# A change to a kernel

A Trainium2 kernel in Tile for eight cores. Each change is traced through the code before it is run; then its result is given, and at the end why.

## The inputs

From the reference program:

~~~python
kernel_name = 'mk_decoder_postln_d1_seqx_r4_303fdc'
~~~

The reference program's inputs, by name, type and shape, before any split over the cores:

~~~text
x: bfloat16 [32, 256, 256]
ctx_1024: bfloat16 [32, 256, 256]
L0_attn_Wq: bfloat16 [256, 256]
L0_attn_Wf: bfloat16 [256, 256]
L0_attn_Wi: bfloat16 [256, 256]
L0_attn_g_weight: bfloat16 [256]
L0_attn_Wo: bfloat16 [256, 256]
L0_xattn_w_kv: bfloat16 [256, 2048]
L0_xattn_w_q: bfloat16 [256, 1024]
L0_xattn_w_out1: bfloat16 [1024, 256]
L0_xattn_w_out2: bfloat16 [256, 256]
L0_xattn_gamma: bfloat16 [256]
L0_ffn_gate_w: bfloat16 [256, 8]
L0_ffn_gate_b: bfloat16 [8]
L0_ffn_w1: bfloat16 [8, 256, 512]
L0_ffn_b1: bfloat16 [8, 512]
L0_ffn_w2: bfloat16 [8, 512, 256]
L0_ffn_b2: bfloat16 [8, 256]
~~~

## The kernel

This version passes the check below.

~~~python
import contextlib
import numpy as np
from concourse import mybir
BF = mybir.dt.bfloat16
F32 = mybir.dt.float32
U16 = mybir.dt.uint16
A = mybir.ActivationFunctionType
OP = mybir.AluOpType
X = mybir.AxisListType.X
C_Q = 0.5 * 32 ** -0.5
LN_EPS = 1e-5
def input_shard_spec():
    s = (("core_a", "core_b", "hbm"), None, None)
    return {"x": s, "ctx_1024": s}
def level_masks():
    s = np.arange(32)[:, None]
    t = np.arange(32)[None, :]
    def lev(h):
        return (s // (2 * h) == t // (2 * h)) & ((s // h) % 2 == 0) & ((t // h) % 2 == 1)
    ms = [s == t, lev(1), lev(2), lev(4) | lev(8) | lev(16)]
    return np.tile(np.stack(ms, axis=1).astype(np.uint16), (4, 1, 1))
def kernel(tc, ins, outs):
    nc = tc.nc
    V, S, G, T = nc.vector, nc.scalar, nc.gpsimd, nc.tensor
    out = outs[0]
    with contextlib.ExitStack() as es:
        cst = es.enter_context(tc.sbuf_pool(name="cst", bufs=1))
        wk = es.enter_context(tc.sbuf_pool(name="wk", bufs=2))
        sm = es.enter_context(tc.sbuf_pool(name="sm", bufs=4))
        ps = es.enter_context(tc.psum_pool(name="ps", bufs=1))
        glst = contextlib.ExitStack()
        gl = glst.enter_context(tc.sbuf_pool(name="gl", bufs=1))
        NB = {"g": 4, "s": 2, "o": 2}
        def bank(tag, shape, dt=F32):
            return ps.tile(shape, dt, name="p" + tag, tag="p" + tag, bufs=NB[tag])
        def merge(*streams):
            live = [[0.0, i, g] for i, g in enumerate(streams)]
            while live:
                live.sort(key=lambda u: (u[0], u[1]))
                try:
                    live[0][0] = next(live[0][2])
                except StopIteration:
                    live.pop(0)
        xt = cst.tile([128, 8, 256], BF, name="xt", tag="xt")
        ct = cst.tile([128, 8, 256], BF, name="ct", tag="ct")
        wq1 = cst.tile([128, 2, 256], BF, name="wq1")
        wf1 = cst.tile([128, 2, 256], BF, name="wf1")
        wi1 = cst.tile([128, 2, 256], BF, name="wi1")
        wo1 = cst.tile([128, 2, 256], BF, name="wo1")
        wkv = gl.tile([128, 2, 2048], BF, name="wkv")
        wq2 = cst.tile([128, 2, 1024], BF, name="wq2")
        wu1 = cst.tile([128, 8, 256], BF, name="wu1")
        wu2 = cst.tile([128, 2, 256], BF, name="wu2")
        w1 = cst.tile([128, 8, 2, 512], BF, name="w1")
        w2 = cst.tile([128, 8, 4, 256], BF, name="w2")
        gw = cst.tile([128, 2], BF, name="gw")
        gam = cst.tile([128, 256], BF, name="gam")
        gtw = cst.tile([128, 2, 8], BF, name="gtw")
        gtb = cst.tile([128, 8], BF, name="gtb")
        b1r = cst.tile([32, 128], BF, name="b1r")
        b2r = cst.tile([8, 256], BF, name="b2r")
        mask = cst.tile([128, 4, 32], U16, name="mask")
        mt = nc.inline_tensor(level_masks().reshape(128, 128), name="lmask")
        def wload(eng, t, n):
            eng.dma_start(out=t[:], in_=ins[n].rearrange("(k p) n -> p k n", p=128))
        xs = ins["x"].rearrange("b (i p) d -> p (b i) d", p=128)
        nc.sync.dma_start(out=xt[:, 0:4], in_=xs[:, 0:4])
        wload(nc.scalar, wf1, "L0_attn_Wf")
        wload(nc.scalar, wq1, "L0_attn_Wq")
        wload(nc.sync, wi1, "L0_attn_Wi")
        nc.sync.dma_start(out=mask[:].rearrange("p a b -> p (a b)"), in_=mt[:])
        cs = ins["ctx_1024"].rearrange("b (i p) d -> p (b i) d", p=128)
        nc.sync.dma_start(out=ct[:, 0:4], in_=cs[:, 0:4])
        wload(nc.sync, wkv, "L0_xattn_w_kv")
        nc.sync.dma_start(out=ct[:, 4:8], in_=cs[:, 4:8])
        wload(nc.sync, wo1, "L0_attn_Wo")
        nc.sync.dma_start(out=gw[:], in_=ins["L0_attn_g_weight"].rearrange("(k p) -> p k", p=128))
        nc.sync.dma_start(out=xt[:, 4:8], in_=xs[:, 4:8])
        wload(nc.sync, wq2, "L0_xattn_w_q")
        wload(nc.sync, wu1, "L0_xattn_w_out1")
        wload(nc.sync, wu2, "L0_xattn_w_out2")
        nc.sync.dma_start(out=gam[:], in_=ins["L0_xattn_gamma"][:].partition_broadcast(128))
        wload(nc.sync, gtw, "L0_ffn_gate_w")
        nc.sync.dma_start(out=gtb[:], in_=ins["L0_ffn_gate_b"][:].partition_broadcast(128))
        nc.sync.dma_start(out=b1r[:], in_=ins["L0_ffn_b1"].rearrange("e (m p) -> (e m) p", p=128))
        nc.sync.dma_start(out=b2r[:], in_=ins["L0_ffn_b2"][:, :])
        for e in range(8):
            nc.sync.dma_start(out=w1[:, e], in_=ins["L0_ffn_w1"][e].rearrange("(k p) n -> p k n", p=128))
            nc.sync.dma_start(out=w2[:, e], in_=ins["L0_ffn_w2"][e].rearrange("(k p) n -> p k n", p=128))
        ident = cst.tile([128, 128], BF, name="ident")
        G.memset(ident[:], 0.0)
        G.affine_select(out=ident[:], in_=ident[:], compare_op=OP.not_equal, fill=1.0, base=0, pattern=[[-1, 128]], channel_multiplier=1)
        ones = cst.tile([128, 1], BF, name="ones")
        G.memset(ones[:], 1.0)
        mhalf = cst.tile([128, 8], F32, name="mhalf")
        G.memset(mhalf[:], -0.5)
        tie = cst.tile([128, 8], F32, name="tie")
        for e in range(8):
            G.memset(tie[:, e:e + 1], -e * 2.0 ** -22)
        V2 = [cst.tile([128, 4, 16, 65], BF, name=f"V2{g}") for g in range(2)]
        for g in range(2):
            G.memset(V2[g][:, :, :, 64:65], 1.0)
        kT = [cst.tile([128, 8, 512], BF, name=f"kT{g}") for g in range(2)]
        ATf = gl.tile([128, 4, 8, 128], BF, name="ATf")
        gwf = cst.tile([128, 2], F32, name="gwf")
        wo1g = cst.tile([128, 2, 256], BF, name="wo1g")
        b1c = cst.tile([128, 32], F32, name="b1c")
        def late_consts():
            V.tensor_copy(gwf[:], gw[:])
            for k in range(2):
                V.tensor_scalar(wo1g[:, k], wo1[:, k], gwf[:, k:k + 1], None, OP.mult)
            pb = bank("o", [128, 32], BF)
            T.transpose(pb[:], b1r[:], ident[0:32, 0:32])
            V.tensor_copy(b1c[:], pb[:])
        def rstd_of(dst, src, n):
            G.tensor_tensor(dst, src, mhalf[:, 0:n], OP.pow)
        def transposed(tag, src, dst, tt0, ntt, eng=None):
            pt = bank(tag, [128, 2, ntt * 128], BF)
            for cb in range(2):
                for i in range(ntt):
                    T.transpose(pt[:, cb, i * 128:(i + 1) * 128], src[:, tt0 + i, cb * 128:(cb + 1) * 128], ident[:])
            V.tensor_copy(dst, pt[:])
        x1 = cst.tile([128, 8, 256], BF, name="x1")
        x2 = cst.tile([128, 8, 256], BF, name="x2", tag="xt")
        mine = cst.tile([128, 8, 256], BF, name="mine", tag="ct")
        def layernorm_to(dst, y, tag, n=4):
            mv = sm.tile([128, n, 2], F32, name="mv", tag="mv" + tag)
            for i in range(n):
                st = sm.tile([128, 6], F32, name="st", tag="st" + tag)
                V.bn_stats(st[:], y(i))
                V.bn_aggr(mv[:, i], st[:])
            ve = sm.tile([128, n], F32, name="ve", tag="ve" + tag)
            V.tensor_scalar(ve[:], mv[:, :, 1], LN_EPS, None, OP.add)
            rs = sm.tile([128, n], F32, name="rs", tag="rs" + tag)
            rstd_of(rs[:], ve[:], n)
            for i in range(n):
                V.tensor_scalar(dst(i), y(i), mv[:, i, 0:1], rs[:, i:i + 1], OP.subtract, OP.mult)
        def kv_proj(g):
            cT = wk.tile([128, 2, 512], BF, name="cT", tag="xT", bufs=3)
            transposed("o", ct, cT[:], g * 4, 4)
            for hp in range(8):
                p = bank("s", [128, 512])
                for k in range(2):
                    T.matmul(p[:], wkv[:, k, hp * 128:(hp + 1) * 128], cT[:, k], start=k == 0, stop=k == 1)
                S.copy(kT[g][:, hp], p[:])
                yield (hp + 1) / 16
            for tt in range(4):
                for n in range(2):
                    p = bank("s", [128, 8, 64])
                    for k in range(2):
                        T.matmul(p[:].rearrange("p a b -> p (a b)"), cT[:, k, tt * 128:(tt + 1) * 128],
                                 wkv[:, k, 1024 + n * 512:1024 + (n + 1) * 512], start=k == 0, stop=k == 1)
                    S.copy(V2[g][:, tt, n * 8:(n + 1) * 8, 0:64], p[:])
                    yield (9 + tt * 2 + n) / 16
        def gla(g):
            N = 22
            xT = wk.tile([128, 2, 512], BF, name="xT", tag="xT", bufs=3)
            transposed("o", xt, xT[:], g * 4, 4)
            Q = gl.tile([128, 2, 512], BF, name="Q", tag="Q", bufs=2)
            K = gl.tile([128, 2, 512], BF, name="K", tag="K", bufs=2)
            a = gl.tile([128, 2, 512], F32, name="a", tag="a")
            v = gl.tile([128, 4, 256], BF, name="v", tag="v", bufs=2)
            for hf in range(2):
                p = bank("g", [128, 512])
                for k in range(2):
                    T.matmul(p[:], wf1[:, k, hf * 128:(hf + 1) * 128], xT[:, k], start=k == 0, stop=k == 1)
                th = gl.tile([128, 512], F32, name="th", tag="th", bufs=2)
                S.activation(th[:], p[:], A.Tanh, scale=0.5)
                G.tensor_scalar(a[:, hf], th[:], 0.5, 0.5, OP.mult, OP.add)
                V.tensor_scalar(K[:, hf], th[:], -0.5, 0.5, OP.mult, OP.add)
                p = bank("g", [128, 512])
                for k in range(2):
                    T.matmul(p[:], wq1[:, k, hf * 128:(hf + 1) * 128], xT[:, k], start=k == 0, stop=k == 1)
                tq = gl.tile([128, 512], F32, name="tq", tag="th", bufs=2)
                S.activation(tq[:], p[:], A.Tanh, scale=0.5)
                V.scalar_tensor_tensor(Q[:, hf], tq[:], 1.0, p[:], OP.add, OP.mult)
                yield (1 + hf) / N
            for t2 in range(2):
                p = bank("o", [128, 2, 256])
                for j in range(2):
                    tt = t2 * 2 + j
                    for k in range(2):
                        T.matmul(p[:, j], xT[:, k, tt * 128:(tt + 1) * 128], wi1[:, k], start=k == 0, stop=k == 1)
                S.copy(v[:, t2 * 2:t2 * 2 + 2], p[:])
            yield 3 / N
            AT32 = gl.tile([128, 4, 8, 32], BF, name="AT32", tag="AT32", bufs=2)
            G.memset(AT32[:], 0.0)
            if g == 0:
                G.memset(ATf[:], 0.0)
            def idx(b, hf, i):
                return (b * 2 + hf) * 2 + i
            BHI = [(b, hf, i) for b in range(2) for hf in range(2) for i in range(2)]
            def pairs(p, hd, h):
                r = slice(hd * 32, hd * 32 + 32)
                for b, hf, i in BHI:
                    for c in range(4):
                        t0 = b * 256 + i * 128 + c * 32
                        if h <= 4:
                            blocks = [(32, 0, 32)]
                        else:
                            blocks = [(j * 2 * h + h, j * 2 * h + h, j * 2 * h + 2 * h) for j in range(32 // (2 * h))]
                        for m, ta, tb in blocks:
                            T.matmul(p[c * 32:c * 32 + m, idx(b, hf, i), ta:tb], K[r, hf, t0:t0 + m], Q[r, hf, t0 + ta:t0 + tb],
                                     start=True, stop=True, tile_position=(hd * 32, c * 32))
            def put(p, hd, li):
                V.copy_predicated(AT32[:, hd], mask[:, li].unsqueeze(1).to_broadcast([128, 8, 32]), p[:])
            def update(h, Ah):
                n = 512 // (2 * h)
                Qv = Q[:].rearrange("p f (n two h) -> p f n two h", two=2, h=h)
                Kv = K[:].rearrange("p f (n two h) -> p f n two h", two=2, h=h)
                Av = Ah.rearrange("p f (n two) -> p f n two", two=2)
                for hf in range(2):
                    V.tensor_tensor(Qv[:, hf, :, 1], Qv[:, hf, :, 1], Av[:, hf, :, 0].unsqueeze(2).to_broadcast([128, n, h]), OP.mult)
                    G.tensor_tensor(Kv[:, hf, :, 0], Kv[:, hf, :, 0], Av[:, hf, :, 1].unsqueeze(2).to_broadcast([128, n, h]), OP.mult)
                if h == 64:
                    return None
                A2 = gl.tile([128, 2, n], F32, name="A2", tag=f"A{h}")
                G.tensor_tensor(A2[:], Av[:, :, :, 0], Av[:, :, :, 1], OP.mult)
                return A2[:]
            def plain(h, li):
                for hd in range(4):
                    p = bank("g", [128, 8, 32])
                    pairs(p, hd, h)
                    put(p, hd, li)
            plain(0, 0)
            yield 4 / N
            V.tensor_tensor(Q[:], Q[:], a[:], OP.mult)
            yield 5 / N
            plain(1, 1)
            yield 6 / N
            Ah = update(1, a[:])
            yield 7 / N
            plain(2, 2)
            yield 8 / N
            Ah = update(2, Ah)
            yield 9 / N
            pg = [bank("g", [128, 8, 32]) for _ in range(4)]
            for hd in range(4):
                pairs(pg[hd], hd, 4)
            Ah = update(4, Ah)
            yield 10 / N
            for hd in range(4):
                pairs(pg[hd], hd, 8)
            Ah = update(8, Ah)
            yield 11 / N
            for hd in range(4):
                pairs(pg[hd], hd, 16)
                put(pg[hd], hd, 3)
            Ah = update(16, Ah)
            yield 12 / N
            for c in range(4):
                r = slice(c * 32, c * 32 + 32)
                V.tensor_copy(ATf[r, :, :, c * 32:c * 32 + 32], AT32[r])
            yield 13 / N
            for hd in range(4):
                r = slice(hd * 32, hd * 32 + 32)
                p = bank("g", [128, 8, 32])
                for b, hf, i in BHI:
                    for c in (0, 2):
                        t0 = b * 256 + i * 128 + c * 32
                        T.matmul(p[c * 32:c * 32 + 32, idx(b, hf, i)], K[r, hf, t0:t0 + 32], Q[r, hf, t0 + 32:t0 + 64],
                                 start=True, stop=True, tile_position=(hd * 32, c * 32))
                for c in (0, 2):
                    r = slice(c * 32, c * 32 + 32)
                    S.copy(ATf[r, hd, :, (c + 1) * 32:(c + 2) * 32], p[r])
            Ah = update(32, Ah)
            yield 14 / N
            for hd in range(4):
                r = slice(hd * 32, hd * 32 + 32)
                p = bank("g", [64, 8, 64])
                for b, hf, i in BHI:
                    t0 = b * 256 + i * 128
                    T.matmul(p[:, idx(b, hf, i)], K[r, hf, t0:t0 + 64], Q[r, hf, t0 + 64:t0 + 128],
                             start=True, stop=True, tile_position=(hd * 32, 0))
                S.copy(ATf[0:64, hd, :, 64:128], p[:])
            update(64, Ah)
            yield 15 / N
            if g == 0:
                late_consts()
            AT128 = gl.tile([128, 4, 4, 128], BF, name="AT128", tag="AT128")
            for hd in range(4):
                r = slice(hd * 32, hd * 32 + 32)
                p = bank("g", [128, 4, 128])
                for b in range(2):
                    for hf in range(2):
                        t0 = b * 256
                        T.matmul(p[:, b * 2 + hf], K[r, hf, t0:t0 + 128], Q[r, hf, t0 + 128:t0 + 256],
                                 start=True, stop=True, tile_position=(hd * 32, 0))
                S.copy(AT128[:, hd], p[:])
            yield 16 / N
            oT = gl.tile([128, 2, 512], BF, name="oT", tag="oT")
            oq = gl.tile([128, 2, 512], BF, name="oq", tag="oq")
            for hf in range(2):
                p = bank("g", [128, 2, 256])
                def av(b, lo, hi, vt, rhs, start, stop):
                    for hd in range(4):
                        c0 = hf * 128 + hd * 32
                        T.matmul(p[hd * 32:hd * 32 + 32, b, lo:hi], v[:, vt, c0:c0 + 32], rhs(hd), start=start, stop=stop,
                                 tile_position=(0, hd * 32))
                for b in range(2):
                    av(b, 0, 128, b * 2, lambda hd: ATf[:, hd, idx(b, hf, 0)], True, True)
                    av(b, 128, 256, b * 2 + 1, lambda hd: ATf[:, hd, idx(b, hf, 1)], True, False)
                    av(b, 128, 256, b * 2, lambda hd: AT128[:, hd, b * 2 + hf], False, True)
                S.activation(oq[:, hf], p[:].rearrange("p a b -> p (a b)"), A.Square)
                V.tensor_copy(oT[:, hf], p[:].rearrange("p a b -> p (a b)"))
                yield (17 + hf) / N
            pss = bank("g", [128, 4])
            for i in range(4):
                for hf in range(2):
                    T.matmul(pss[:, i:i + 1], oq[:, hf, i * 128:(i + 1) * 128], ones[:], start=hf == 0, stop=hf == 1)
            ms = sm.tile([128, 4], F32, name="ms", tag="ms")
            V.tensor_scalar(ms[:], pss[:], 1.0 / 256, 1e-5 / C_Q ** 2, OP.mult, OP.add)
            rr = sm.tile([128, 4], F32, name="rr", tag="rr")
            rstd_of(rr[:], ms[:], 4)
            y = wk.tile([128, 4, 256], F32, name="y1", tag="y", bufs=2)
            for j in range(2):
                p = bank("g", [128, 2, 256])
                for i2 in range(2):
                    i = j * 2 + i2
                    for hf in range(2):
                        T.matmul(p[:, i2], oT[:, hf, i * 128:(i + 1) * 128], wo1g[:, hf], start=hf == 0, stop=hf == 1)
                for i2 in range(2):
                    i = j * 2 + i2
                    V.scalar_tensor_tensor(y[:, i], p[:, i2], rr[:, i:i + 1], xt[:, g * 4 + i], OP.mult, OP.add)
                yield (20 + j) / N
            layernorm_to(lambda i: x1[:, g * 4 + i], lambda i: y[:, i], "1")
            yield 1.0
        def xattn(g):
            N = 8 + 32 + 6
            done = 0
            xT = wk.tile([128, 2, 512], BF, name="x1T", tag="xT", bufs=3)
            transposed("o", x1, xT[:], g * 4, 4)
            qT = wk.tile([128, 8, 512], BF, name="qT", tag="qT", bufs=1)
            for hp in range(8):
                p = bank("s", [128, 512])
                for k in range(2):
                    T.matmul(p[:], wq2[:, k, hp * 128:(hp + 1) * 128], xT[:, k], start=k == 0, stop=k == 1)
                V.tensor_copy(qT[:, hp], p[:])
                done += 1
                yield done / N
            aT = wk.tile([128, 8, 512], BF, name="aT", tag="aT", bufs=1)
            for b in range(2):
                att = wk.tile([128, 2, 16, 64], BF, name="att", tag="att", bufs=2)
                for hq in range(4):
                    po = [bank("o", [128, 4, 65]) for _ in range(2)]
                    for h2 in range(2):
                        hp = hq * 2 + h2
                        pp = [bank("s", [128, 2, 256]) for _ in range(2)]
                        for jt in range(2):
                            for e in range(2):
                                r = slice(e * 64, e * 64 + 64)
                                T.matmul(pp[e][:, jt], kT[g][r, hp, b * 256 + jt * 128:b * 256 + jt * 128 + 128],
                                         qT[r, hp, b * 256:b * 256 + 256], start=True, stop=True)
                        P = []
                        for e in range(2):
                            P.append(wk.tile([128, 2, 256], BF, name="P", tag="P", bufs=4))
                            S.activation(P[e][:], pp[e][:], A.Exp, scale=0.125)
                        for e in range(2):
                            for it in range(2):
                                for jt in range(2):
                                    T.matmul(po[it][:, h2 * 2 + e], P[e][:, jt, it * 128:it * 128 + 128],
                                             V2[g][:, b * 2 + jt, hp * 2 + e], start=jt == 0, stop=jt == 1)
                        done += 2
                        yield done / N
                    for it in range(2):
                        rc = sm.tile([128, 4], F32, name="rc", tag="rc")
                        V.reciprocal(rc[:], po[it][:, :, 64])
                        V.tensor_tensor(att[:, it, hq * 4:hq * 4 + 4], po[it][:, :, 0:64],
                                        rc[:].unsqueeze(2).to_broadcast([128, 4, 64]), OP.mult)
                for it in range(2):
                    pt = bank("o", [128, 8, 128], BF)
                    for kb in range(8):
                        T.transpose(pt[:, kb], att[:, it, kb * 2:kb * 2 + 2].rearrange("p a b -> p (a b)"), ident[:])
                    V.tensor_copy(aT[:, :, (b * 2 + it) * 128:(b * 2 + it + 1) * 128], pt[:])
            r1 = wk.tile([128, 2, 512], BF, name="r1", tag="r1", bufs=1)
            for m in range(2):
                p = bank("s", [128, 512])
                for k in range(8):
                    T.matmul(p[:], wu1[:, k, m * 128:(m + 1) * 128], aT[:, k], start=k == 0, stop=k == 7)
                S.activation(r1[:, m], p[:], A.Relu)
                done += 1
                yield done / N
            y = wk.tile([128, 4, 256], F32, name="y2", tag="y", bufs=2)
            mv = sm.tile([128, 4, 2], F32, name="mv2", tag="mvx")
            ve = sm.tile([128, 4], F32, name="ve2", tag="vex")
            rs = sm.tile([128, 4], F32, name="rs2", tag="rsx")
            for j in range(2):
                p = bank("o", [128, 2, 256])
                for i2 in range(2):
                    i = j * 2 + i2
                    for k in range(2):
                        T.matmul(p[:, i2], r1[:, k, i * 128:(i + 1) * 128], wu2[:, k], start=k == 0, stop=k == 1)
                for i2 in range(2):
                    i = j * 2 + i2
                    st = sm.tile([128, 6], F32, name="st2", tag="stx")
                    V.bn_stats(st[:], p[:, i2])
                    V.bn_aggr(mv[:, i], st[:])
                    V.scalar_tensor_tensor(y[:, i], p[:, i2], mv[:, i, 0:1], gam[:], OP.subtract, OP.mult)
                done += 1
                yield done / N
            V.tensor_scalar(ve[:], mv[:, :, 1], 1e-5, None, OP.add)
            rstd_of(rs[:], ve[:], 4)
            for i in range(4):
                V.scalar_tensor_tensor(y[:, i], y[:, i], rs[:, i:i + 1], x1[:, g * 4 + i], OP.mult, OP.add)
            layernorm_to(lambda i: x2[:, g * 4 + i], lambda i: y[:, i], "2")
            yield 1.0
        def moe(g):
            xT = wk.tile([128, 2, 512], BF, name="x2T", tag="xT", bufs=3)
            transposed("g", x2, xT[:], g * 4, 4)
            pl = bank("g", [128, 4, 8])
            for i in range(4):
                for k in range(2):
                    T.matmul(pl[:, i], xT[:, k, i * 128:(i + 1) * 128], gtw[:, k], start=k == 0, stop=k == 1)
            lg = sm.tile([128, 4, 8], F32, name="lg", tag="lg")
            lt = sm.tile([128, 4, 8], F32, name="lt", tag="lt")
            t8 = sm.tile([128, 4, 8], F32, name="t8", tag="t8")
            ex = sm.tile([128, 4, 8], F32, name="ex", tag="ex")
            mk = sm.tile([128, 4, 8], F32, name="mk", tag="mk")
            sd = sm.tile([128, 4], F32, name="sd", tag="sd")
            w = sm.tile([128, 4, 8], F32, name="w", tag="w")
            wb = sm.tile([128, 4, 8], BF, name="wb", tag="wb")
            V.tensor_tensor(lg[:], pl[:], gtb[:].unsqueeze(1).to_broadcast([128, 4, 8]), OP.add)
            V.tensor_tensor(lt[:], lg[:], tie[:].unsqueeze(1).to_broadcast([128, 4, 8]), OP.add)
            for i in range(4):
                V.max(t8[:, i], lt[:, i])
            V.tensor_tensor(ex[:], lg[:], t8[:, :, 0:1].to_broadcast([128, 4, 8]), OP.subtract)
            S.activation(ex[:], ex[:], A.Exp)
            V.tensor_reduce(sd[:], ex[:], X, OP.add)
            V.reciprocal(sd[:], sd[:])
            V.tensor_tensor(mk[:], lt[:], t8[:, :, 1:2].to_broadcast([128, 4, 8]), OP.is_ge)
            V.tensor_tensor(ex[:], ex[:], mk[:], OP.mult)
            V.tensor_tensor(w[:], ex[:], sd[:].unsqueeze(2).to_broadcast([128, 4, 8]), OP.mult)
            V.tensor_copy(wb[:], w[:])
            pw = bank("g", [8, 4, 128], BF)
            for i in range(4):
                T.transpose(pw[:, i], wb[:, i], ident[:])
            wT = sm.tile([8, 4, 128], BF, name="wT", tag="wT")
            V.tensor_copy(wT[:], pw[:])
            yield 0.05
            acc = wk.tile([128, 4, 256], F32, name="acc", tag="y", bufs=2)
            for j in range(2):
                p = bank("g", [128, 2, 256])
                for i2 in range(2):
                    T.matmul(p[:, i2], wT[:, j * 2 + i2], b2r[:], start=True, stop=True)
                V.tensor_tensor(acc[:, j * 2:j * 2 + 2], p[:], x2[:, g * 4 + j * 2:g * 4 + j * 2 + 2], OP.add)
            yield 0.08
            for e in range(8):
                hT = wk.tile([128, 4, 512], BF, name="hT", tag="hT")
                for m in range(4):
                    p = bank("g", [128, 512])
                    for k in range(2):
                        T.matmul(p[:], w1[:, e, k, m * 128:(m + 1) * 128], xT[:, k], start=k == 0, stop=k == 1)
                    bias = b1c[:, e * 4 + m:e * 4 + m + 1]
                    if m != 3:
                        S.activation(hT[:, m], p[:], A.Relu, bias=bias)
                    else:
                        V.tensor_scalar(hT[:, m], p[:], bias, 0.0, OP.add, OP.max)
                    yield 0.08 + 0.9 * (e * 6 + m + 1) / 48
                for j in range(2):
                    p = bank("g", [128, 2, 256])
                    for i2 in range(2):
                        i = j * 2 + i2
                        for k in range(4):
                            T.matmul(p[:, i2], hT[:, k, i * 128:(i + 1) * 128], w2[:, e, k], start=k == 0, stop=k == 3)
                    for i2 in range(2):
                        i = j * 2 + i2
                        V.scalar_tensor_tensor(acc[:, i], p[:, i2], w[:, i, e:e + 1], acc[:, i], OP.mult, OP.add)
                    if e == 7:
                        t0 = g * 4 + j * 2
                        layernorm_to(lambda i: mine[:, t0 + i], lambda i: acc[:, j * 2 + i], "3", n=2)
                    yield 0.08 + 0.9 * (e * 6 + 5 + j) / 48
        merge(gla(0), kv_proj(0))
        merge(xattn(0), gla(1), kv_proj(1))
        glst.close()
        merge(xattn(1), moe(0))
        evp = es.enter_context(tc.sbuf_pool(name="evp", bufs=1))
        every = [evp.tile([128, 8, 512], BF, name=f"every{q}") for q in range(4)]
        ov = out.rearrange("(r b) (i p) d -> p r (b i) d", r=8, p=128)
        with tc.collective(replica_groups=[list(range(8))], shared_outs=[t[:] for t in every], sems=4) as cc:
            def ship(q):
                src = mine[:, q * 2:q * 2 + 2].rearrange("p a b -> p (a b)")
                cc.remote_dma_broadcast_einops(every[q][:], src, remote_sem=cc.sems[q], repeat="R p f -> S p R f")
            def land(q):
                cc.wait_inc(cc.sems[q], 16, acquire=[every[q][:]])
                for t in range(2):
                    eng = nc.sync if t else nc.scalar
                    eng.dma_start(out=ov[:, :, q * 2 + t], in_=every[q][:, :, t * 256:(t + 1) * 256])
            ship(0)
            ship(1)
            land(0)
            land(1)
            merge(moe(1))
            ship(2)
            ship(3)
            land(2)
            land(3)
~~~

## The check

Each version is built for the chip and then run in the instruction-level simulator with its race detector on. The run must end, and the outputs must be finite and agree with the reference within bounds. A version can fail by a data race, a semaphore race, a deadlock, NaN or inf, wrong values, a read of memory that it has not written, or a refusal by the build. The simulator fills memory that was never written with NaN and refuses most reads of bytes that still belong to an earlier tile. Tile gives a tile its slot at its first write; tiles of one tag take their slots in the order in which the code first writes them, while other ready work may be reordered; a deadlock over slots is found when the kernel is built. The race detector takes semaphore waits and drains, with what follows from them, as order. Queue order serves between TensorE's matmuls and transposes, except in the row-tile case below; on another engine it does not order a compute instruction's write after an earlier compute instruction's read, whatever the distance. It also counts as data races, when nothing orders them, two engines on one PSUM bank and 32-partition quadrant, reads included; two matmuls from different row tiles of one tiling mode into one bank and quadrant; and two Pool instructions in which different Q7 cores both read or both write the same 16 partitions, the cores being counted from each operand's start partition. A wait on an engine's compute instruction covers its earlier compute instructions. Most reads of SBUF or PSUM bytes last written under another tensor's name are refused, padding included.

## Change 1, to the kernel above

~~~diff
--- before.py
+++ after.py
@@ -121,8 +121,8 @@
                     T.transpose(pt[:, cb, i * 128:(i + 1) * 128], src[:, tt0 + i, cb * 128:(cb + 1) * 128], ident[:])
             V.tensor_copy(dst, pt[:])
         x1 = cst.tile([128, 8, 256], BF, name="x1")
-        x2 = cst.tile([128, 8, 256], BF, name="x2", tag="xt")
-        mine = cst.tile([128, 8, 256], BF, name="mine", tag="ct")
+        x2 = xt
+        mine = ct
         def layernorm_to(dst, y, tag, n=4):
             mv = sm.tile([128, n, 2], F32, name="mv", tag="mv" + tag)
             for i in range(n):
@@ -469,10 +469,11 @@
                         t0 = g * 4 + j * 2
                         layernorm_to(lambda i: mine[:, t0 + i], lambda i: acc[:, j * 2 + i], "3", n=2)
                     yield 0.08 + 0.9 * (e * 6 + 5 + j) / 48
-        merge(gla(0), kv_proj(0))
-        merge(xattn(0), gla(1), kv_proj(1))
+        with tc.block(schedule_with_timeline_sim=True):
+            merge(gla(0), kv_proj(0))
+            merge(xattn(0), gla(1), kv_proj(1))
+            merge(xattn(1), moe(0))
         glst.close()
-        merge(xattn(1), moe(0))
         evp = es.enter_context(tc.sbuf_pool(name="evp", bufs=1))
         every = [evp.tile([128, 8, 512], BF, name=f"every{q}") for q in range(4)]
         ov = out.rearrange("(r b) (i p) d -> p r (b i) d", r=8, p=128)
~~~

### Trace

1. The diff, hunk by hunk.
 - Hunk 1: `x2` and `mine` stop being tiles of `cst` under tags "xt" and "ct" and become the tiles `xt` and `ct`, each [128, 8, 256] BF, 4096 bytes per partition.
 - Hunk 2: the first two `merge` calls and `merge(xattn(1), moe(0))` go into one `tc.block(schedule_with_timeline_sim=True)`. `glst.close()` moves behind the third merge. `evp` still opens after it.

2. Space and shapes. `cst` has bufs=1, so x2 already shared the slot of xt and mine that of ct; the bytes are equal. Between the old and new places of `glst.close()` no pool opens: `cst`, `wk`, `sm` and `ps` are open from the top, and moe(0) takes tiles only from `wk`, `sm` and `ps`. `every` (4 x 8192 bytes) is still reserved after the close. No growth.

3. Does x2 overwrite xt before its last reader? gla(g) reads `xt` in `transposed("o", xt, xT[:], g * 4, 4)` and as the residual `xt[:, g * 4 + i]`. xattn(g) writes `x2[:, g * 4 + i]` in its final `layernorm_to`. For g=0 that is xt[:, 0:4].
 The residual read gives y1, y1 gives x1, and xattn(0) reads x1 through PE transposes before it can form y2. The write is therefore downstream of every reader of xt[:, 0:4] by data. For g=1 the range is 4:8, with the same chain.

4. Does x2(0) meet gla(1) in the merge? xattn(0) writes columns 0:4 while gla(1) reads 4:8, filled by `nc.sync.dma_start(out=xt[:, 4:8], ...)`. The bytes are disjoint. If dependencies were taken more coarsely, they would only add order in code direction, which makes no cycle.

5. Is the VectorE write after the VectorE residual read ordered by more than queue order? The V read of xt precedes the V writes of x1. PE waits for x1 to transpose it, and V waits for PE to copy `pt`. A wait on an engine's compute instruction covers its earlier compute instructions, so the read is ordered before the x2 write by waits. The PE reads of xt are earlier on PE than those transposes. This closes.

6. mine over ct. kv_proj(g) reads `ct` only through PE transposes at `g * 4`. moe(g) writes `mine[:, t0 + i]`, t0 = g*4 + j*2, from acc. That acc depends on x2(g), which depends on V2[g] and kT[g], products of kv_proj(g). First trip: t0=0, columns 0 and 1; last of moe(0): columns 2 and 3. moe(1) covers 4..7.
 `ship(0)` and `ship(1)` read columns 0:4, written by moe(0). moe(1) then writes 4:8 while those sends may be in flight; disjoint. The reads in `ship` name the same tensor that was written, so no bytes are read under a foreign name.

7. Uninitialised reads: moe(g) reads x2[:, g*4..], fully written by four tensor_scalar calls in `layernorm_to`. All eight columns of mine are written before `ship(3)`. Nothing falls back to raw input without a dependency, because the writer precedes the reader in code and both use one tile.

8. Can the wider block deadlock over slots? Code order of first writes is unchanged. Tag "xT" (3 slots): gla0, kv0, xattn0, gla1, kv1, xattn1, moe0. Tag "y" (2 slots): the y tiles, with acc of moe(0) ahead of xattn(1)'s y2. Tag "pg" (4 banks): `pg` holds all four in gla, and no other live stream in that merge takes "g"; moe(0)'s first "g" bank comes after gla(1)'s last.
 With each tag taken in code order, the earliest unfinished instruction finds its predecessors allocated and their accessors earlier in the code, so it can proceed. Removing the xt-to-x2 and ct-to-mine handovers only removes waits on slots.

9. Does reordering break PSUM rules? Each bank in `pairs` is used by one `hd`, thus one row tile; a reused bank passes through the reader (`put`, `S.copy`) first. `pp[e]` gives each 64-row half its own bank. In `av` all operands start at row 0. Dependencies of Q and K between `pairs(...)` and `update(...)` are operand accesses and survive any schedule that keeps dependencies.

10. Closing the gl pool later: gl tiles (`wkv`, `ATf`, the rotating ones) are last used in gla(1) and kv_proj(1), inside the block. `every` is first written by the collective afterwards, so reuse of gl's bytes follows all their accessors. How `tc.block` with this argument schedules is not printed; the Trainium skill does not say.

11. Weighing. No race, stale read or space fault follows from the lines. The riskiest access is x2's write into xt during gla(1), closed by the index `g * 4 + i` and the chain through x1. Residual doubt lies with the block's scheduler, where the build could object or a slot wait could stick. The forecast is a pass.

Verdict before the run: it passes the check (chance of passing: 75 in 100).

### Result

The version passed the check.

## Why change 1 passed

A near version deadlocked:

~~~text
concourse.bass_interp.DeadlockException: Deadlock detected!
Tile x2_192 (needed by I-3413, InstTensorScalarPtr from kernel.py::137) is waiting for a slot of tag 'xt' of pool 'cst' (bufs=1); all of that tag's slots are held by xt_109.
If the tiles on a line above must be live at the same time, raise bufs= for their tag or give some of them another tag.
Core 0, ins I-3435, InstMatmult from kernel.py::121 deadlocked waiting for instruction I-3413, InstTensorScalarPtr from kernel.py::137 to complete in instruction I-3435
Core 0, ins I-3436, InstMatmult from kernel.py::121 deadlocked waiting for instruction I-3414, InstTensorScalarPtr from kernel.py::137 to complete in instruction I-3436
[cut]
~~~

From that version to this one:

~~~diff
--- before.py
+++ after.py
@@ -122,6 +122,6 @@
             V.tensor_copy(dst, pt[:])
         x1 = cst.tile([128, 8, 256], BF, name="x1")
-        x2 = cst.tile([128, 8, 256], BF, name="x2", tag="xt")
-        mine = cst.tile([128, 8, 256], BF, name="mine", tag="ct")
+        x2 = xt
+        mine = ct
         def layernorm_to(dst, y, tag, n=4):
             mv = sm.tile([128, n, 2], F32, name="mv", tag="mv" + tag)
~~~

The place most likely to break was the slot handover. `cst` has bufs=1, so with `x2 = cst.tile([128, 8, 256], BF, name="x2", tag="xt")` the first write of x2 needs the slot of `xt`. The lines `x2 = xt` and `mine = ct` leave one tile per tag, so no write to `x2` or `mine` waits for the release of a slot.

The near version differs only in those lines. Its message says that I-3413, the `V.tensor_scalar(dst(i), ...)` of `layernorm_to`, waits for tag 'xt' while xt_109 holds it; the matmults that wait on I-3413 and I-3414 are `T.transpose` calls.

Without the block, the same tagged tiles pass. Code order alone does not explain the deadlock: gla(1) emits its last residual read from 20/22, before xattn(0), at 44/46, emits its x2 write. The likely rule, inferred from the message and from the pass without the block, and not printed in the code, is that a tile first written outside `tc.block` and used inside it keeps its slot until the block ends, while x2 is needed inside.

Sharing the bytes stays correct. xattn(0) writes columns 0:4 only after gla(0)'s reads, through x1, while gla(1) reads 4:8. The `mine` write follows kv_proj(g)'s reads of the same columns through kT and V2.

On a chip. No chip run of this version is shown, and a pass in the simulator leaves that open.

The trace in hindsight. Step 8 decided it, with "Removing the xt-to-x2 and ct-to-mine handovers only removes waits on slots". The weak point is also in step 8: its argument that "their accessors earlier in the code, so it can proceed" would have cleared the near version too, which deadlocked although the last read of `xt` stands earlier in the code. The trace did not see that the handover and the block are incompatible. Step 10 named the scheduling of `tc.block` as not printed, and step 11 kept a doubt about a stuck slot; the result settles that doubt for this version. The dependency chains in steps 3 to 6 hold up when recounted.

To carry over. When code moves into a `tc.block`, check each tile first written inside it that shares a full tag with a tile first written outside. Code order of the old tile's last read did not save the near version, whereas reusing the old tile by name needs no slot.
